# A change to a kernel

A Trainium2 kernel in raw Bass. Each change is traced through the code before it is run; then its result is given, and at the end why.

## The inputs

From the reference program:

~~~python
kernel_name = 'mk_xattn_ffn_d1_seqx_r4_2b3bef'
~~~

The reference program's inputs, by name, type and shape:

~~~text
x: float32 [8, 512, 512]
ctx_2048: float32 [8, 1601, 512]
L0_xattn_wq: float32 [512, 512]
L0_xattn_bq: float32 [512]
L0_xattn_wkv: float32 [1024, 512]
L0_xattn_bkv: float32 [1024]
L0_xattn_wp: float32 [512, 512]
L0_xattn_bp: float32 [512]
L0_ffn_w_gate: float32 [512, 8]
L0_ffn_wi_0: float32 [8, 512, 256]
L0_ffn_wi_1: float32 [8, 512, 256]
L0_ffn_wo: float32 [8, 256, 512]
~~~

## The kernel

This version passes the check below. Parts that the changes do not touch are left out, as marked.

~~~python
import itertools
from contextlib import ExitStack, contextmanager
import concourse.bass as bass
from concourse import mybir
F32 = mybir.dt.float32
F16 = mybir.dt.float16
BF16 = mybir.dt.bfloat16
I32 = mybir.dt.int32
U32 = mybir.dt.uint32
ALU = mybir.AluOpType
ACT = mybir.ActivationFunctionType
AX = mybir.AxisListType
P = 128
B, N, C = 8, 512, 512
M = 1601
H, DH = 16, 32
E, TOPK, FF = 8, 2, 256
CC = C // P
QT = N // P
HB = P // DH
NBLK = H // HB
# ... lines 22 to 26 left out
ROUND = 12582912.0
# ... lines 28 to 32 left out
        def sem(name):
            sems.append(held.enter_context(nc.semaphore(name)))
            return sems[-1]
# ... lines 36 to 42 left out
        self.eng, self.sem, self.n = eng, sem, 0
# ... lines 44 to 76 left out
    done(dve.scalar_tensor_tensor(out=tmp, in0=var, scalar=EPS, in1=tmp, op0=ALU.add, op1=ALU.mult))
# ... lines 78 to 82 left out
GROUPS = -(-KT // GROUP)
SLOTS = HB * GROUPS
UNITS = B * NBLK
# ... lines 86 to 101 left out
TT = B * N // P
TILES = (B * N * TOPK + E * (P - 1)) // P
assert B * N * TOPK % P == 0
# ... lines 105 to 107 left out
    return P if kt < KT - 1 else TAIL
def steps_of(job):
    kind, _, r = job
# ... lines 111 to 117 stand in the diff
QUANT_SLOTS_FIRST = dict(q_round=0, q_ints=1, q_turn=2)
FOLLOWS = {
    "gate": dict(logits=1), "project": dict(y=1, bp_add=2, x_add=6, x2_store=11), "q_project": dict(q_u=1, q_high=4, q_low=5, q_store=8),
    "wp_turn": dict(wp_copy=1), "wp_row": dict(wp_spread=1),
}
FOLLOWS_END = {
    "gate": dict(logits=1), "project": dict(y=1, x2=2, x2_store=3), "turn": dict(turned=1, project=2),
    "xn_turn": dict(xn_copy=1, gate=2), "q_turn": dict(q_turned=1), "q_project": dict(q_u=1, q_high=2, q_low=3, q_store=5),
    "wp_turn": dict(wp_copy=1), "wp_row": dict(wp_spread=1),
}
FIRST, END = -64, LAST + 48
class Plan:
    def __init__(self):
        self.table = {}
        for b in range(B):
            main = b > 0
            at = NBLK * (b - 1) * SLOTS if main else FIRST
# ... lines 135 to 167 left out
        for u in range(UNITS):
# ... lines 169 to 176 left out
            load = [len(group_tiles(s % GROUPS)) for s in range(SLOTS)]
# ... lines 178 to 204 left out
        self.work, self.bank, self.turn, self.finish = {}, {}, {}, {}
# ... lines 206 to 235 left out
    def at(self, name, s):
        return self.table.get((name, s), [])
def attention_pass(nc, k, t):
    plan = Plan()
    with phase(nc) as (block, sem):
# ... lines 241 to 246 left out
        bp_added, x_added = sem("a_bp_added"), [sem(f"a_x_added{n}") for n in range(2)]
        first_in, first_keys = [sem(f"a_first_in{n}") for n in range(CC)], sem("a_first_keys")
        ctx_high, ctx_split = sem("a_ctx_high"), sem("a_ctx_split")
        out_copied, inverted, out_step, out_ready, dve_step = (
            sem("a_" + x) for x in ("out_copied", "inverted", "out_step", "out_ready", "dve_step"))
        x_in = [sem(f"a_x_in{n}") for n in range(2)]
        measured, q_measured, padded = sem("a_measured"), sem("a_q_measured"), sem("a_padded")
        rounded, o_ints, biased, x2_ready, rooted, centred, xn_high, xn_low = (
            sem("a_" + x) for x in ("rounded", "o_ints", "biased", "x2_ready", "rooted", "centred", "xn_high", "xn_low"))
        x2_out = [sem(f"a_x2_out{m}") for m in range(QT)]
        xn_out = [sem(f"a_xn_out{n}") for n in range(2)]
# ... lines 258 to 260 left out
        q_out = [sem(f"a_q_out{n}") for n in range(2)]
        scaled = sem("a_scaled")
        first_split = sem("a_first_split")
        biases_in, rows_in, biases, gate_high, kv_in, kv_high, kv_low = (
            sem("a_" + x) for x in ("biases_in", "rows_in", "biases", "gate_high", "kv_in", "kv_high", "kv_low"))
# ... lines 266 to 271 left out
        wq_raw, wp_raw = t["o_full"]
        sx_diag, wp_diag = (t["x_in"][n][:, :].rearrange("p (t n) -> p t n", t=QT) for n in range(2))
# ... lines 274 to 277 left out
        def wait_x2(eng, b, m):
            if b + 1 < B:
                eng.wait_ge(x_added[m % 2], 16 * ((b * QT + m) // 2 + 1))
            else:
                eng.wait_ge(x2_ready, m + 1)
# ... lines 283 to 291 left out
        def wait_freed(eng, job):
            eng.wait_ge(free[plan.bank[job]], plan.turn[job] + 1)
# ... lines 294 to 297 left out
        def token_rows(a, b, m):
            return a[(b * QT + m) * P:(b * QT + m + 1) * P, :]
# ... lines 300 to 312 left out
        def stack_keys(eng, u, h, heads, landed):
            wait_freed(eng, ("k", u, 2 + h))
            a, e = STACK_CUTS[h], STACK_CUTS[h + 1]
            for j in heads:
                for s in range(TERMS):
                    eng.dma_start(t["k_stack"][u % 2][s * DH:(s + 1) * DH, j, a:e],
                                  t["k_parts"][j * DH:(j + 1) * DH, s % 2, a:e]).then_inc(landed, 16)
        def wait_keys(eng, u, h):
            by_pool = TERMS * HB // 2 if u % 2 == 0 and h == 0 else 0
            eng.wait_ge(keys_in[h][u % 2], 16 * (TERMS * HB * (u // 2 + 1) - by_pool))
# ... lines 323 to 332 left out
        def _(sp):
            def load_queries(v):
                sp.wait_ge(q_out[v % 2], 32 * (v // 2 + 1))
# ... lines 336 to 338 left out
                for s in range(TERMS):
                    sp.dma_start(t["q_stack"][v % 2][s * DH:(s + 1) * DH, :, :],
                                 t["q_t"][1 if s == 2 else 0, kb, :, b * N:(b + 1) * N]
                                 .rearrange("(j d) n -> d j n", d=DH)).then_inc(queries_in[v % 2], 16)
            for s in range(FIRST, END):
                for b, _ in plan.at("q_load", s):
                    if b >= 1:
                        for n in range(2):
                            sp.wait_ge(q_out[n], 32 * (NBLK // 2) * b)
# ... lines 348 to 367 left out
                for b, _ in plan.at("sx_load", s):
                    sp.wait_ge(sx_out, 16 * b)
                    wait_freed(sp, ("q_project", b - 1, NBLK - 1))
                    sp.dma_start(t["sx_row"][:, :],
                                 t["sx"][b * N:(b + 1) * N][None, :].to_broadcast([P, N])).then_inc(sx_in, 16)
                for b, kb in plan.at("q_store", s):
                    i = b * NBLK + kb
                    sp.wait_ge(q_low, i + 1)
                    sp.dma_start(t["q_t"][:, kb, :, b * N:(b + 1) * N].rearrange("s p n -> p s n"),
                                 t["q_parts"][i % 2][:, :, :]).then_inc(q_out[i % 2], 16)
                    sp.dma_start(t["q_full"][kb, :, b * N:(b + 1) * N], t["xm"][:, kb, :]).then_inc(q_out[i % 2], 16)
                for b, m in plan.at("q_flip", s):
                    i = b * QT + m
                    sp.wait_ge(q_ints, i + 1)
                    if m == 0:
                        wait_freed(sp, ("q_project", b - 1, NBLK - 1))
                    sp.dma_start_transpose(t["xq_t"][:, :, m * P:(m + 1) * P], t["xq"][:, :]).then_inc(xq_flipped, 16)
                for b, m in plan.at("flip", s):
                    i = b * QT + m
                    sp.wait_ge(o_ints, i + 1)
                    if i >= 1:
                        wait_freed(sp, ("project", (i - 1) // QT, (i - 1) % QT))
                    sp.dma_start_transpose(t["oq_t"][:, :, :], t["oq"][:, :]).then_inc(o_flipped, 16)
                for b, m in plan.at("xn_flip", s):
                    i = b * QT + m
                    sp.wait_ge(xn_low, i + 1)
                    if i >= 2:
                        wait_freed(sp, ("gate", (i - 2) // QT, (i - 2) % QT))
# ... lines 396 to 406 stand in the diff
                for b, m in plan.at("xn_store", s):
                    i = b * QT + m
                    sp.wait_ge(xn_low, i + 1)
                    sp.dma_start(token_rows(t["xn"], b, m),
                                 t["xn_parts"][i % 2][:, :, :].rearrange("p s c -> p (s c)").bitcast(F32)).then_inc(xn_out[i % 2], 16)
            for n in range(2):
                sp.wait_ge(xn_out[n], 16 * B * QT // 2)
        @block.tensor
        def _(pe):
# ... lines 416 to 430 left out
            def begin(job):
                if plan.turn[job] >= 1:
                    pe.wait_ge(freed(job), plan.turn[job])
            def project_keys(job, m):
# ... lines 435 to 438 left out
                if m == 0:
# ... lines 440 to 442 left out
                    wait_split(pe, CC * (4 * (u // NBLK) + r + 1))
# ... lines 444 to 472 left out
            def project_outputs(job):
# ... lines 474 to 477 left out
                else:
                    wait_freed(pe, ("turn", b, m))
# ... lines 480 to 605 left out
        def _(act):
            def exponentials(s):
# ... lines 608 to 615 left out
                act.activation(t["p"][s % NP][0:r, 0:len(tiles) * N], t["ps_s"][s % 2][0:r, 0:len(tiles) * N],
                               ACT.Exp, scale=float(DH) ** -0.5 / WSCALE).then_inc(shifted, 1)
            def keys_high(u, r):
# ... lines 619 to 626 left out
                act.activation(t["k_parts"][:, 0, a:e], bank(("k", u, r))[:, 0:e - a], ACT.Identity,
                               bias=t["bk"][:, u % NBLK:u % NBLK + 1]).then_inc(highs, 1)
            def values_high(u, r):
# ... lines 630 to 633 left out
                act.copy(t["v"][u % 2][:, tiles[0]:tiles[-1] + 1, :, :].rearrange("p t h c -> p (t h) c")[:, :, 0:DH],
                         bank(("v", u, r))[:, 0:len(tiles) * P].rearrange("p (t d) -> p t d", d=DH)).then_inc(highs, 1)
            def copy_out(head):
                v, j = head // HB, head % HB
                act.wait_ge(used, GROUPS * (head + 1))
                if j == 0 and v >= 2:
                    act.wait_ge(out_ready, v - 1)
                act.copy(t["o_sums"][v % 2][:, j, :, :],
                         t["ps_o"][:, 0:QT * VC].rearrange("p (q c) -> p q c", q=QT)).then_inc(out_copied, 1)
            def context_high(b, n):
# ... lines 644 to 650 left out
                if b >= 1 and c == 0:
                    wait_matmuls(act, ("v", NBLK * b - 1, r))
# ... lines 653 to 658 left out
            def weight_ints(n, raw, rounded, ints):
                act.wait_ge(rounded, 1)
                for half in range(2):
                    act.activation(w_q[n][half][:, :, :], raw[:, 2 * half:2 * half + 2, :], ACT.Identity,
                                   bias=t["unround"][:, 0:1]).then_inc(ints, 1)
# ... lines 664 to 667 left out
            for s in range(FIRST, END):
                for _ in plan.at("kv_high_k", s):
                    split_high(0)
                for _ in plan.at("kv_high_v", s):
                    split_high(1)
                    act.dma_start(t["bv_row"][:, :], t["bkv"][C:2 * C][None, :].to_broadcast([P, C])).then_inc(rows_in, 16)
                    act.dma_start(t["bp_row"][:, :], t["bp"][None, :].to_broadcast([P, C])).then_inc(rows_in, 16)
                for _ in plan.at("wq_ints", s):
                    weight_ints(0, wq_raw, wq_rounded, wq_ints)
                for _, half in plan.at("wp_ints", s):
                    act.wait_ge(wp_rounded, 1)
                    act.activation(w_q[1][half], wp_raw[:, 2 * half:2 * half + 2, :], ACT.Identity,
                                   bias=t["unround"][:, 0:1]).then_inc(wp_ints, 1)
# ... lines 681 to 690 left out
                for b, m in plan.at("q_centre", s):
                    wait_rooted(act, b)
                    act.activation(t["xm"][:, m, :], t["xm"][:, m, :], ACT.Identity,
                                   bias=t["q_nmean"][:, m:m + 1]).then_inc(q_centred, 1)
                for b, m in plan.at("q_round", s):
                    act.wait_ge(q_scaled, 2 * b + 2)
                    act.activation(t["xm"][:, m, :], t["xm"][:, m, :], ACT.Identity, bias=t["toround"][:, 0:1],
                                   scale=t["q_mul"][:, m:m + 1]).then_inc(q_rounded, 1)
                for b, m in plan.at("q_ints", s):
# ... lines 700 to 705 left out
                    act.activation(t["xq"][:, :], t["xm"][:, m, :], ACT.Identity,
                                   bias=t["unround"][:, 0:1]).then_inc(q_ints, 1)
# ... lines 708 to 712 left out
                for b, kb in plan.at("q_high", s):
                    i = b * NBLK + kb
                    wait_freed(act, ("q_project", b, kb))
                    if i >= 2:
                        act.wait_ge(q_out[i % 2], 32 * (i // 2))
# ... lines 718 to 723 stand in the diff
                for b, m in plan.at("ints", s):
                    i = b * QT + m
                    act.wait_ge(rounded, i + 1)
                    if i > QT * (B - 1):
                        wait_matmuls(act, ("turn", B - 1, m - 1))
                    elif i >= 1:
                        act.wait_ge(o_flipped, 16 * i)
                    act.activation(t["oq"][:, :], t["o_full"][b % 2][:, m, :], ACT.Identity,
                                   bias=t["unround"][:, 0:1]).then_inc(o_ints, 1)
                for b, m in plan.at("turned", s):
                    i = b * QT + m
                    job = ("turn", b, m)
                    wait_matmuls(act, job)
                    if i >= 1:
                        wait_matmuls(act, ("project", (i - 1) // QT, (i - 1) % QT))
# ... lines 739 to 744 stand in the diff
                                   bias=t["nmean"][:, m:m + 1]).then_inc(centred, 1)
                for b, m in plan.at("high", s):
                    i = b * QT + m
                    act.wait_ge(centred, i + 1)
                    if i < 2:
                        wait_matmuls(act, ("wp_turn", 0, 1))
                    if i >= 2:
                        act.wait_ge(xn_out[i % 2], 16 * (i // 2))
                        if i - 2 < QT * (B - 1):
                            act.wait_ge(xn_flipped[i % 2], 16 * (i // 2))
                        else:
                            wait_matmuls(act, ("xn_turn", B - 1, m - 2))
                    act.activation(t["xn_parts"][i % 2][:, 0, :], t["o_full"][b % 2][:, m, :], ACT.Identity,
                                   scale=t["rstd"][:, m:m + 1]).then_inc(xn_high, 1)
# ... lines 759 to 767 left out
        def _(dve):
# ... lines 769 to 784 left out
            def values_low(u, r):
# ... lines 786 to 789 left out
                dve.tensor_tensor(v[:, :, DH:2 * DH],
                                  bank(job)[:, 0:len(tiles) * P].rearrange("p (t d) -> p t d", d=DH),
                                  v[:, :, 0:DH], ALU.subtract).then_inc(freed(job), 1)
            def invert(v):
                dve.wait_ge(out_copied, HB * (v + 1))
                dve.reciprocal(t["o_inv"][:, v, :, :], t["o_sums"][v % 2][:, :, :, 2 * DH]).then_inc(inverted, 1)
            def guess_inverse(var, v, rstd):
                done(dve.tensor_scalar(v, var, EPS, None, ALU.add))
                return dve.tensor_scalar(rstd.bitcast(I32), v.bitcast(I32), -0.5, float(0x5F3759DF), ALU.mult, ALU.add)
# ... lines 799 to 804 left out
            def weight_scale(n, raw, loaded, rounded):
# ... lines 806 to 814 left out
                dve.tensor_scalar(raw[:, :, :], raw[:, :, :], -QMAX, ROUND, ALU.max, ALU.add).then_inc(rounded, 1)
# ... lines 816 to 823 left out
            for s in range(FIRST, END):
# ... lines 825 to 858 left out
                for _ in plan.at("wp_round", s):
                    dve.tensor_scalar(wp_raw[:, :, :], wp_raw[:, :, :], -QMAX, ROUND, ALU.max,
# ... lines 861 to 866 left out
                for _ in plan.at("wp_spread", s):
                    job = ("wp_row", 0, 0)
# ... lines 869 to 872 left out
                for u, r in plan.at("k_ends", s):
                    keys_low(u, r)
                for u, r in plan.at("v_ends", s):
# ... lines 876 to 881 stand in the diff
                for b, _ in plan.at("q_aggregate", s):
                    if b >= 1:
                        wait_rooted(dve, b - 1)
# ... lines 885 to 889 left out
                    guess = guess_inverse(t["q_mv"][:, :, 1], t["q_var"][:, :], t["q_rstd"][:, :])
                    if b >= 1:
                        guess.then_inc(q_measured, 1)
                    else:
                        done(guess)
                        done(dve.tensor_scalar(t["q_nmean"][:, :], t["q_mv"][:, :, 0], -1.0, None, ALU.mult))
                        r, rstd = t["tmp"][:, :], t["q_rstd"][:, :]
                        for n in range(3):
                            done(dve.tensor_tensor(r, rstd, rstd, ALU.mult))
                            done(dve.tensor_tensor(r, r, t["q_var"][:, :], ALU.mult))
                            done(dve.tensor_scalar(r, r, -0.5, 1.5, ALU.mult, ALU.add))
                            last = dve.tensor_tensor(rstd, rstd, r, ALU.mult)
# ... lines 902 to 908 left out
                for b, _ in plan.at("q_scales", s):
# ... lines 910 to 913 left out
                    done(dve.tensor_tensor(t["tmp"][:, :], t["q_amax"][:, :], t["q_rstd"][:, :], ALU.mult))
# ... lines 915 to 920 left out
                    dve.tensor_tensor(t["q_mul"][:, :], t["tmp"][:, :], t["q_rstd"][:, :], ALU.mult).then_inc(q_scaled, 1)
# ... lines 922 to 927 left out
                for b, kb in plan.at("q_u", s):
# ... lines 929 to 932 left out
                    dve.scalar_tensor_tensor(out=t["xm"][:, kb, :], in0=bank(job)[:, :], scalar=t["sq"][:, kb:kb + 1],
                                             in1=t["sx_row"][:, :], op0=ALU.mult, op1=ALU.mult).then_inc(freed(job), 1)
                for b, kb in plan.at("q_low", s):
                    i = b * NBLK + kb
                    dve.wait_ge(q_high, i + 1)
                    dve.scalar_tensor_tensor(out=t["q_parts"][i % 2][:, 1, :], in0=t["xm"][:, kb, :],
                                             scalar=t["bq"][:, kb:kb + 1], in1=t["q_parts"][i % 2][:, 0, :],
                                             op0=ALU.add, op1=ALU.subtract).then_inc(q_low, 1)
                for b, m in plan.at("amax", s):
                    dve.wait_ge(out_ready, NBLK * (b + 1))
                    done(dve.tensor_reduce(t["o_amax"][:, m:m + 1], t["o_full"][b % 2][:, m, :], AX.X, ALU.max,
                                           apply_absolute_value=True))
                for b, _ in plan.at("scales", s):
                    done(dve.tensor_scalar(t["so"][:, :], t["o_amax"][:, :], 1.0 / QMAX, 1e-8, ALU.mult, ALU.max))
                    if b >= 1:
# ... lines 948 to 959 stand in the diff
                for b, _ in plan.at("aggregate", s):
                    mv = t["moments"][:, b * QT:(b + 1) * QT, :]
                    for m in range(QT):
                        last = dve.bn_aggr(mv[:, m, :], t["st"][:, QT + m, :])
# ... lines 964 to 973 stand in the diff
                                             op0=ALU.mult, op1=ALU.subtract).then_inc(xn_low, 1)
                for b, m in plan.at("logits", s):
                    job = ("gate", b, m)
# ... lines 977 to 981 left out
        def _(pool):
            out_done = Steps(pool, out_step)
            def normalise(v):
                b, kb = v // NBLK, v % NBLK
                sums, out = t["o_sums"][v % 2], t["o_full"][b % 2][:, :, kb * P:(kb + 1) * P]
                heads = out.rearrange("p q (j d) -> p j q d", d=DH)
                pool.wait_ge(out_copied, HB * (v + 1))
                if kb == 0 and b >= 2:
                    pool.wait_ge(xn_low, QT * (b - 1))
                out_done(pool.tensor_tensor(heads, sums[:, :, :, 0:DH], sums[:, :, :, DH:2 * DH], ALU.add))
                pool.wait_ge(inverted, v + 1)
                out_done(pool.tensor_tensor(heads, heads, t["o_inv"][:, v, :, :, None].to_broadcast([P, HB, QT, DH]),
                                            ALU.mult))
                pool.tensor_tensor(out, out, t["bv_row"][:, None, kb * P:(kb + 1) * P].to_broadcast([P, QT, P]),
                                   ALU.add).then_inc(out_ready, 1)
# ... lines 997 to 1006 left out
            for s in range(FIRST, END):
                if s == 0:
                    pool.wait_ge(rows_in, 32)
# ... lines 1010 to 1012 left out
                for u, h in plan.at("stack", s):
                    if u == 0 and h == 0:
                        stack_keys(pool, u, h, range(HB // 2, HB), first_keys)
                for b, n in plan.at("context", s):
# ... lines 1017 to 1020 left out
                    if ahead < B * 4 * CC:
                        load_context(pool, ahead // (4 * CC), ahead % (4 * CC), ctx_in)
                for b, _ in plan.at("q_norm", s):
                    if b == 0:
                        continue
                    pool.wait_ge(q_measured, b)
                    if b >= 1:
                        pool.wait_ge(q_centred, b * QT)
                        pool.wait_ge(q_scaled, 2 * b)
# ... lines 1030 to 1035 stand in the diff
                        pool.wait_ge(xn_low, b * QT)
# ... lines 1037 to 1043 stand in the diff
                                   accum_op=ALU.add).then_inc(bp_added, 16)
                for b, m in plan.at("x_add", s):
                    pool.wait_ge(bp_added, 16 * (b * QT + m + 1))
                    pool.dma_start(t["o_full"][b % 2][:, m, :], token_rows(t["x"], b, m),
# ... lines 1048 to 1060 stand in the diff
        t = dict(t)
        t["ctx"] = sb("ctx", [P, 2, CC, KT * P], F16)
        t["ctx_raw"] = [sb(f"ctx_raw{n}", [P, 512]) for n in range(NRAW)]
        t["v"] = [sb(f"v{n}", [P, KT, HB, VC], F16) for n in range(2)]
        t["k_stack"] = [sb(f"k_stack{n}", [TERMS * DH, HB, M], F16) for n in range(2)]
# ... lines 1066 to 1068 left out
        t["q_stack"] = [sb(f"q_stack{n}", [TERMS * DH, HB, N], F16) for n in range(2)]
        t["o_sums"] = [sb(f"o_sums{n}", [P, HB, QT, VC]) for n in range(2)]
        t["o_full"] = [sb(f"o_full{n}", [P, QT, C]) for n in range(2)]
        t["oq"], t["oq_t"] = sb("oq", [P, C], BF16), sb("oq_t", [P, CC, P], BF16)
        t["x_in"] = [sb(f"x_in{n}", [P, C]) for n in range(2)]
        t["xn_parts"] = [sb(f"xn_parts{n}", [P, 2, C], F16) for n in range(2)]
        t["xn_t"] = [sb(f"xn_t{n}", [P, 2, CC, P], F16) for n in range(2)]
        t["xm"], t["xq"], t["xq_t"] = sb("xm", [P, QT, C]), sb("xq", [P, C], BF16), sb("xq_t", [P, CC, N], BF16)
# ... lines 1077 to 1089 left out
def judge_range(nc, k, t):
    with ExitStack() as held, phase(nc) as (block, sem):
# ... lines 1092 to 1095 left out
        step, ready, summed = sem("j_step"), sem("j_ready"), sem("j_summed")
        @block.vector
        def _(dve):
# ... lines 1099 to 1109 left out
            dve.tensor_reduce(fit[:, :], worst[:, :], AX.X, ALU.min).then_inc(ready, 1)
# ... lines 1111 to 1113 left out
        def _(pe):
            pe.wait_ge(ready, 1)
            pe.matmul(ps[0:1, 0:1], fit[:, :], k["ones"][:, 0:1], start=True, stop=True).then_inc(summed, 1)
def attention_with_maximum(nc, k, t):
    ROUNDS = [range(0, 8), range(8, KT)]
    with ExitStack() as held:
# ... lines 1120 to 1135 left out
        with nc.Fori(0, B) as b, nc.Fori(0, NBLK) as kb, phase(nc) as (block, sem):
# ... lines 1137 to 1144 left out
            def _(sp):
# ... lines 1146 to 1150 left out
                sp.dma_start(bv[:, :], t["bkv"][bass.ds(kb * P + C, P)][None, :].to_broadcast([P, P])).then_inc(loaded, 16)
# ... lines 1152 to 1154 left out
                sp.wait_ge(biased, 1)
# ... lines 1156 to 1209 left out
            def _(dve):
# ... lines 1211 to 1244 left out
                dve.tensor_tensor(out[:, :, :], out[:, :, :], bv[:, None, :].to_broadcast([P, QT, P]),
                                  ALU.add).then_inc(biased, 1)
def project_outputs(nc, k, t):
    with ExitStack() as held:
        sb = lambda name, shape, dt=F32: sbuf(nc, held, "u_" + name, shape, dt)
        o, xin, x2 = ([sb(f"{x}{n}", [P, QT, C]) for n in range(2)] for x in ("o", "xin", "x2"))
# ... lines 1251 to 1256 left out
        st, mv = sb("st", [P, QT, 6]), sb("mv", [P, QT, 2])
        so = [sb(f"so{n}", [P, QT]) for n in range(2)]
        amax, inv, std, rstd, tmp, shift = (sb(n, [P, QT]) for n in ("amax", "inv", "std", "rstd", "tmp", "shift"))
# ... lines 1260 to 1263 left out
        with nc.Fori(0, B // ROUNDS) as i, phase(nc) as (block, sem):
# ... lines 1265 to 1269 left out
            o_in, x_in, x2_out, xn_out = (
                [sem(f"u_{x}{n}") for n in range(2)] for x in ("o_in", "x_in", "x2_out", "xn_out"))
            @block.sync
            def _(sp):
                rows = lambda a, n: a[bass.ds(i * (ROUNDS * N) + n * N, N), :].rearrange("(t p) c -> p t c", p=P)
                def load(n):
                    if n >= 2:
                        sp.wait_ge(quantized, n - 1)
                        sp.wait_ge(x2_ready, QT * (n - 1))
                    sp.dma_start(o[n % 2][:, :, :], rows(t["o"], n)).then_inc(o_in[n % 2], 16)
                    sp.dma_start(xin[n % 2][:, :, :], rows(t["x"], n)).then_inc(x_in[n % 2], 16)
                load(0)
                load(1)
                for n in range(ROUNDS):
                    sp.wait_ge(x2_ready, QT * (n + 1))
                    sp.dma_start(rows(t["x2"], n), x2[n % 2][:, :, :]).then_inc(x2_out[n % 2], 16)
# ... lines 1286 to 1290 left out
                for n in range(2):
                    sp.wait_ge(x2_out[n], 16 * ROUNDS // 2)
                    sp.wait_ge(xn_out[n], 16 * ROUNDS // 2)
            @block.gpsimd
            def _(pool):
                def add_bias(n):
                    pool.wait_ge(x_in[n % 2], 16 * (n // 2 + 1))
                    pool.tensor_tensor(xin[n % 2][:, :, :], xin[n % 2][:, :, :],
                                       t["bp_row"][:, None, :].to_broadcast([P, QT, C]), ALU.add).then_inc(biased, 1)
                add_bias(0)
                for n in range(ROUNDS):
                    pool.wait_ge(biased, n + 1)
                    if n >= 2:
                        pool.wait_ge(x2_out[n % 2], 16 * (n // 2))
                        pool.wait_ge(normed, n - 1)
                    for m in range(QT):
                        pool.wait_ge(scaled, QT * n + m + 1)
                        pool.tensor_tensor(x2[n % 2][:, m, :], y[:, m, :], xin[n % 2][:, m, :],
                                           ALU.add).then_inc(x2_ready, 1)
# ... lines 1310 to 1315 left out
            def _(act):
# ... lines 1317 to 1322 left out
                for n in range(ROUNDS):
                    if n + 1 < ROUNDS:
                        copy_integers(n + 1)
                    act.wait_ge(measured, n + 1)
                    act.activation(std[:, :], mv[:, :, 1], ACT.Sqrt, bias=k["eps"][:, 0:1]).then_inc(rooted, 1)
# ... lines 1328 to 1345 left out
            def _(dve):
                done = Steps(dve, step)
                def quantize(n):
# ... lines 1349 to 1358 left out
                    dve.tensor_scalar(oq[n % 2][:, :, :], o[n % 2][:, :, :], ROUND, None, ALU.subtract).then_inc(quantized, 1)
# ... lines 1360 to 1367 left out
                for n in range(ROUNDS):
                    if n + 1 < ROUNDS:
                        quantize(n + 1)
                    for m in range(QT):
                        dve.wait_ge(projected, QT * n + m + 1)
                        if n >= 1 and m == 0:
                            dve.wait_ge(x2_ready, QT * n)
# ... lines 1375 to 1379 left out
                    for m in range(QT):
                        dve.wait_ge(x2_ready, QT * n + m + 1)
# ... lines 1382 to 1385 left out
                    last.then_inc(measured, 1)
                    dve.wait_ge(rooted, n + 1)
# ... lines 1388 to 1392 left out
            def _(pe):
                def project(n):
# ... lines 1395 to 1439 left out
PIECES = 3
NW = 4
ON_VECTOR = (3, 13, 14, 15, 16, 17, 18)
ON_TENSOR = [i for i in range(PIECES * E) if i not in ON_VECTOR]
# ... lines 1444 to 1446 left out
def route(nc, k, t):
    with ExitStack() as held, phase(nc) as (block, sem):
# ... lines 1449 to 1456 left out
        def wait_read(eng, i):
            if i in ON_VECTOR:
                eng.wait_ge(split_vector, ON_VECTOR.index(i) + 1)
            else:
                eng.wait_ge(subtracted, ON_TENSOR.index(i) + 1)
# ... lines 1462 to 1497 left out
        before = sb("before", [P, P])
# ... lines 1499 to 1532 left out
        def _(act):
# ... lines 1534 to 1536 left out
            def low_piece(j):
                act.wait_ge(subtracted, j + 1)
                act.copy(weight_piece(ON_TENSOR[j], 1), ps_low[j % 2][:, :, :]).then_inc(split_tensor, 1)
            ready = iter(range(len(ON_TENSOR)))
            def pieces(first, last):
                for i in range(first, last):
                    high_piece(i)
                    if i in ON_TENSOR and ON_TENSOR.index(i) >= 1:
                        low_piece(next(ready))
            act.wait_ge(made, 1)
            act.copy(lane[:, :, :], lane_i[:, :, :].to_broadcast([P, P, 2]))
            act.copy(number[:, :, :], number_i[:, :, :].to_broadcast([P, TILES, 2])).then_inc(spread, 1)
            pieces(0, 3)
            act.wait_ge(gap_ready, 1)
            act.activation(ratio[:, :], gap[:, :], ACT.Exp, scale=1.0 / WSCALE).then_inc(ratio_ready, 1)
            pieces(3, 13)
            for c in range(TOPK):
                act.wait_ge(tile_ready, TOPK)
                act.activation(mark(c, 0), tile_hot[c], ACT.Identity,
                               scale=row_1[:, 0:1]).then_inc(marked[c], 1)
            pieces(13, PIECES * E)
            for j in ready:
                low_piece(j)
        @block.tensor
        def _(pe):
            def subtract(j):
                i = ON_TENSOR[j]
# ... lines 1564 to 1579 left out
            for c in range(TOPK):
                pe.wait_ge(marked[c], 2)
                for n in range(TT):
                    last = pe.matmul(ps_table[:, 0:VALUES * TILES], lane_hot[c][:, n // 2, :, n % 2],
                                     marks[c][:, n // 2, :, :, n % 2].rearrange("p v q -> p (v q)"),
                                     start=(c == 0 and n == 0), stop=(c == TOPK - 1 and n == TT - 1))
                if c == TOPK - 1:
                    last.then_inc(listed, 1)
                for j in (range(12, 14) if c == 0 else range(14, len(ON_TENSOR))):
                    subtract(j)
        @block.vector
        def _(dve):
            done = Steps(dve, step)
            lows = iter(ON_VECTOR)
            def low_pieces(count):
                flat = lambda a: a.rearrange("p a b -> p (a b)")
                for i in itertools.islice(lows, count):
                    dve.wait_ge(high, i + 1)
                    dve.scalar_tensor_tensor(out=flat(weight_piece(i, 1)), in0=flat(raw[i % NW][:, :, :]),
                                             scalar=WSCALE, in1=flat(weight_piece(i, 0)), op0=ALU.mult,
                                             op1=ALU.subtract).then_inc(split_vector, 1)
# ... lines 1601 to 1671 left out
            def over(a, count):
                return a.rearrange("p (h two) -> p h two", two=2)[:, :, None, :].to_broadcast([P, TT // 2, count, 2])
            def along(a, count):
                return a[:, None, :, :].to_broadcast([P, TT // 2, count, 2])
# ... lines 1676 to 1689 left out
                                  ALU.mult).then_inc(marked[c], 1)
            done(dve.tensor_tensor(passed[:, :, :], tile_f[:, :, None].to_broadcast([1, TILES, E]),
                                   starts[0:1, None, :].to_broadcast([1, TILES, E]), ALU.is_ge))
            done(dve.tensor_reduce(of_tile[:, :], passed[:, :, :], AX.X, ALU.add))
            done(dve.tensor_scalar(of_tile[:, :], of_tile[:, :], -1.0, None, ALU.add))
            dve.tensor_copy(t["expert_of"][:, :], of_tile[:, :])
            low_pieces(len(ON_VECTOR))
            dve.wait_ge(listed, 1)
            done(dve.tensor_copy(table[:, :, :].rearrange("p v q -> p (v q)"), ps_table[:, 0:VALUES * TILES]))
            dve.tensor_tensor(t["slot_weight"][:, :], table[:, 2, :], table[:, 3, :], ALU.add)
            dve.tensor_scalar(empty[:, :], table[:, 0, :], 0.0, None, ALU.is_equal)
            done(dve.scalar_tensor_tensor(out=token[:, :], in0=table[:, 1, :], scalar=float(P), in1=table[:, 0, :],
                                          op0=ALU.mult, op1=ALU.add))
# ... lines 1703 to 1708 left out
            done(dve.scalar_tensor_tensor(out=partner[:, :], in0=partner[:, :], scalar=float(-P), in1=empty[:, :],
                                          op0=ALU.add, op1=ALU.max))
            dve.tensor_copy(t["partners"][:, :], partner[:, :])
            dve.scalar_tensor_tensor(out=t["targets"][:, :], in0=token[:, :], scalar=-1.0, in1=empty[:, :],
                                     op0=ALU.add, op1=ALU.max)
            done(dve.tensor_scalar(t["slot_weight"][:, :], t["slot_weight"][:, :], 1.0 / WSCALE, None, ALU.mult))
NX = 6
NY = 4
NZ = 5
NR = 3
BEHIND = 6
ADDED = 4
def run_experts(nc, k, t):
    with ExitStack() as held, phase(nc) as (block, sem):
# ... lines 1723 to 1728 left out
        it = [sb(f"it{n}", [P, 2, MB, P], F16) for n in range(2)]
# ... lines 1730 to 1736 left out
        x_in = [sem(f"f_x_in{n}") for n in range(NX)]
# ... lines 1738 to 1745 left out
        def _(pool):
            def gather(n):
                if n >= NX:
                    pool.wait_ge(begun, n - NX + 1)
                pool.indirect_dma_start(
                    out=xs[n % NX][:, :], out_offset=None, in_=t["xr"][:, :],
                    in_offset=bass.IndirectOffsetOnAxis(ap=t["slots"][:, n:n + 1], axis=0)).then_inc(x_in[n % NX], 16)
# ... lines 1753 to 1762 left out
            def scatter(n):
                pool.wait_ge(added, n + 1)
                pool.indirect_dma_start(
                    out=t["out"][:, :], out_offset=bass.IndirectOffsetOnAxis(ap=t["targets"][:, n:n + 1], axis=0),
                    in_=z[n % NZ][:, :], in_offset=None,
                    bounds_check=B * N - 1, oob_is_err=False).then_inc(z_out[n % NZ], 16)
# ... lines 1769 to 1785 left out
        def _(pe):
            def turn_x(n):
                pe.wait_ge(x_in[n % NX], 16 * (n // NX + 1))
# ... lines 1789 to 1966 left out
~~~

## The check

Each version is built for the chip and then run in the instruction-level simulator with its race detector on. The run must end, and the outputs must be finite and agree with the reference within bounds. A version can fail by a data race, a semaphore race, a deadlock, NaN or inf, wrong values, a read of memory that it has not written, or a refusal by the build. The simulator fills memory that was never written with NaN and refuses most reads of bytes that still belong to an earlier tile.

## Change 1, to the kernel above

~~~diff
--- before.py
+++ after.py
@@ -111,7 +111,7 @@
     width = KEY_CUTS[r + 1] - KEY_CUTS[r] if kind == "k" else P
     return [width] * (TERMS * CC * (1 if kind == "k" else len(RANGE_TILES[r])))
 OUT_SLOTS = dict(round=0, ints=3, flip=4, project=10, stats=24)
-OUT_SLOTS_END = dict(load=0, bias=4, round=0, ints=1, turn=2, stats=8)
+OUT_SLOTS_END = dict(load=-40, bias=-30, round=0, ints=1, turn=2, stats=8)
 NORM_SLOTS = dict(centre=0, high=1, low=2, xn_flip=4, xn_store=6, gate=16)
 NORM_SLOTS_END = dict(centre=0, high=1, low=2, xn_turn=3, xn_store=3)
 QUANT_SLOTS = dict(q_round=0, q_ints=3, q_flip=4)
@@ -396,11 +396,10 @@
                     sp.dma_start_transpose(t["xn_t"][i % 2][:, :, :, :].rearrange("p s c n -> p (s c) n"),
                                            t["xn_parts"][i % 2][:, :, :].rearrange("p s c -> p (s c)")).then_inc(xn_flipped[i % 2], 16)
                 for b, m in plan.at("load", s):
-                    if m >= 2:
-                        sp.wait_ge(x2_ready, m - 1)
-                    else:
-                        wait_freed(sp, ("wp_row", 0, 0))
-                    sp.dma_start(t["x_in"][m % 2][:, :], token_rows(t["x"], b, m)).then_inc(x_in[m % 2], 16)
+                    if m == 0:
+                        for n in range(2):
+                            sp.wait_ge(q_out[n], 32 * (NBLK // 2) * B)
+                    sp.dma_start(t["xm"][:, m, :], token_rows(t["x"], b, m)).then_inc(x_in[m % 2], 16)
                 for b, m in plan.at("x2_store", s):
                     wait_x2(sp, b, m)
                     sp.dma_start(token_rows(t["x2"], b, m), t["o_full"][b % 2][:, m, :]).then_inc(x2_out[m], 16)
@@ -718,6 +717,8 @@
                     act.activation(t["q_parts"][i % 2][:, 0, :], t["xm"][:, kb, :], ACT.Identity,
                                    bias=t["bq"][:, kb:kb + 1]).then_inc(q_high, 1)
                 for b, m in plan.at("round", s):
+                    if b == B - 1:
+                        continue
                     act.wait_ge(scaled, b + 1)
                     act.activation(t["o_full"][b % 2][:, m, :], t["o_full"][b % 2][:, m, :], ACT.Identity,
                                    bias=t["toround"][:, 0:1], scale=t["o_mul"][:, m:m + 1]).then_inc(rounded, 1)
@@ -739,6 +740,8 @@
                     act.copy(t["oq_t"][:, :, :],
                              bank(job)[:, :].bitcast(BF16)[:, 0:C].rearrange("p (c n) -> p c n", c=CC)).then_inc(freed(job), 1)
                 for b, m in plan.at("centre", s):
+                    if b == B - 1:
+                        continue
                     act.wait_ge(rooted, b + 1)
                     act.wait_ge(x2_out[m], 16 * (b + 1))
                     act.activation(t["o_full"][b % 2][:, m, :], t["o_full"][b % 2][:, m, :], ACT.Identity,
@@ -876,6 +879,17 @@
                     values_low(u, r)
                 if s > LAG + 2 and (s - LAG - 2) % SLOTS == 0 and s <= LAST + LAG + 2:
                     invert((s - LAG - 2) // SLOTS - 1)
+                for v, _ in plan.at("normalise", s):
+                    if v == UNITS - 1:
+                        sums, out = t["o_sums"][v % 2], t["o_full"][(B - 1) % 2][:, :, (NBLK - 1) * P:NBLK * P]
+                        heads = out.rearrange("p q (j d) -> p j q d", d=DH)
+                        dve.wait_ge(rows_in, 32)
+                        done(dve.tensor_tensor(heads, sums[:, :, :, 0:DH], sums[:, :, :, DH:2 * DH], ALU.add))
+                        dve.wait_ge(inverted, v + 1)
+                        done(dve.tensor_tensor(heads, heads, t["o_inv"][:, v, :, :, None].to_broadcast([P, HB, QT, DH]),
+                                               ALU.mult))
+                        dve.tensor_tensor(out, out, t["bv_row"][:, None, (NBLK - 1) * P:NBLK * P].to_broadcast([P, QT, P]),
+                                          ALU.add).then_inc(out_ready, 1)
                 for b, m in plan.at("q_stats", s):
                     dve.wait_ge(q_in, 16 * (b + 1))
                     done(dve.bn_stats(t["st"][:, m, :], t["xm"][:, m, :]))
@@ -948,12 +962,21 @@
                         dve.wait_ge(rounded, b * QT)
                     dve.reciprocal(t["o_mul"][:, :], t["so"][:, :]).then_inc(scaled, 1)
                     dve.wait_ge(scaled, b + 1)
+                for b, m in plan.at("round", s):
+                    if b == B - 1:
+                        dve.tensor_scalar(t["o_full"][b % 2][:, m, :], t["o_full"][b % 2][:, m, :], t["o_mul"][:, m:m + 1],
+                                          ROUND, ALU.mult, ALU.add).then_inc(rounded, 1)
                 for b, m in plan.at("y", s):
                     job = ("project", b, m)
                     wait_matmuls(dve, job)
                     dve.scalar_tensor_tensor(out=t["o_full"][b % 2][:, m, :], in0=bank(job)[:, :],
                                              scalar=t["so"][:, m:m + 1], in1=t["sp_row"][:, :], op0=ALU.mult,
                                              op1=ALU.mult).then_inc(freed(job), 1)
+                for b, m in plan.at("x2", s):
+                    wait_freed(dve, ("project", b, m))
+                    dve.wait_ge(biased, m + 1)
+                    dve.tensor_tensor(t["o_full"][b % 2][:, m, :], t["o_full"][b % 2][:, m, :], t["xm"][:, m, :],
+                                      ALU.add).then_inc(x2_ready, 1)
                 for b, m in plan.at("stats", s):
                     wait_x2(dve, b, m)
                     done(dve.bn_stats(t["st"][:, QT + m, :], t["o_full"][b % 2][:, m, :]))
@@ -964,10 +987,31 @@
                     done(last)
                     if b >= 1:
                         dve.wait_ge(xn_high, b * QT)
-                    guess_inverse(mv[:, :, 1], t["var"][:, :], t["rstd"][:, :]).then_inc(measured, 1)
+                    guess = guess_inverse(mv[:, :, 1], t["var"][:, :], t["rstd"][:, :])
+                    if b < B - 1:
+                        guess.then_inc(measured, 1)
+                    else:
+                        done(guess)
+                        done(dve.tensor_scalar(t["nmean"][:, :], mv[:, :, 0], -1.0, None, ALU.mult))
+                        r, rstd = t["tmp"][:, :], t["rstd"][:, :]
+                        for n in range(3):
+                            done(dve.tensor_tensor(r, rstd, rstd, ALU.mult))
+                            done(dve.tensor_tensor(r, r, t["var"][:, :], ALU.mult))
+                            done(dve.tensor_scalar(r, r, -0.5, 1.5, ALU.mult, ALU.add))
+                            last = dve.tensor_tensor(rstd, rstd, r, ALU.mult)
+                            if n < 2:
+                                done(last)
+                        last.then_inc(rooted, 1)
+                for b, m in plan.at("centre", s):
+                    if b == B - 1:
+                        dve.wait_ge(rooted, b + 1)
+                        dve.wait_ge(x2_out[m], 16 * (b + 1))
+                        dve.tensor_scalar(t["o_full"][b % 2][:, m, :], t["o_full"][b % 2][:, m, :], t["nmean"][:, m:m + 1],
+                                          None, ALU.add).then_inc(centred, 1)
                 for b, m in plan.at("low", s):
                     i = b * QT + m
                     dve.wait_ge(rooted, b + 1)
+                    dve.wait_ge(centred, i + 1)
                     dve.wait_ge(xn_high, i + 1)
                     dve.scalar_tensor_tensor(out=t["xn_parts"][i % 2][:, 1, :], in0=t["o_full"][b % 2][:, m, :],
                                              scalar=t["rstd"][:, m:m + 1], in1=t["xn_parts"][i % 2][:, 0, :],
@@ -1030,6 +1074,8 @@
                     out_done(pool.tensor_scalar(t["q_nmean"][:, :], t["q_mv"][:, :, 0], -1.0, None, ALU.mult))
                     inverse_std(t["q_var"][:, :], t["q_rstd"][:, :]).then_inc(q_rooted, 1)
                 for b, _ in plan.at("norm", s):
+                    if b == B - 1:
+                        continue
                     mv = t["moments"][:, b * QT:(b + 1) * QT, :]
                     pool.wait_ge(measured, b + 1)
                     if b >= 1:
@@ -1037,7 +1083,8 @@
                     out_done(pool.tensor_scalar(t["nmean"][:, :], mv[:, :, 0], -1.0, None, ALU.mult))
                     inverse_std(t["var"][:, :], t["rstd"][:, :]).then_inc(rooted, 1)
                 for v, _ in plan.at("normalise", s):
-                    normalise(v)
+                    if v < UNITS - 1:
+                        normalise(v)
                 for b, m in plan.at("bp_add", s):
                     wait_freed(pool, ("project", b, m))
                     pool.dma_start(t["o_full"][b % 2][:, m, :], t["bp"][None, :].to_broadcast([P, C]),
@@ -1048,13 +1095,7 @@
                                    accum_op=ALU.add).then_inc(x_added[m % 2], 16)
                 for b, m in plan.at("bias", s):
                     pool.wait_ge(x_in[m % 2], 16 * (m // 2 + 1))
-                    pool.tensor_tensor(t["x_in"][m % 2][:, :], t["x_in"][m % 2][:, :], t["bp_row"][:, :],
-                                       ALU.add).then_inc(biased, 1)
-                for b, m in plan.at("x2", s):
-                    wait_freed(pool, ("project", b, m))
-                    pool.wait_ge(biased, m + 1)
-                    pool.tensor_tensor(t["o_full"][b % 2][:, m, :], t["o_full"][b % 2][:, m, :], t["x_in"][m % 2][:, :],
-                                       ALU.add).then_inc(x2_ready, 1)
+                    pool.tensor_tensor(t["xm"][:, m, :], t["xm"][:, m, :], t["bp_row"][:, :], ALU.add).then_inc(biased, 1)
 def attention(nc, k, t):
     with ExitStack() as held:
         sb = lambda name, shape, dt=F32: sbuf(nc, held, "a_" + name, shape, dt)
~~~

### Trace

1. The hunks in order.
 - `OUT_SLOTS_END`: `load` 0 to -40, `bias` 4 to -30.
 - SP `load`: drops `x2_ready, m - 1` and the `wp_row` wait. At m == 0 it waits for all of `q_out`. It writes `xm[:, m, :]` and increments `x_in[m % 2]`.
 - Act `round` and `centre`: skip b = 7.
 - DVE: takes `normalise` of v = 31 (`o_sums[1]`, `o_full[1]`, `out_ready`).
 - DVE: takes `round` (`rounded`), `x2` (`x2_ready`), the inverse root (`rooted`) and `centre` (`centred`) for b = 7. `low` gains a wait on `centred`.
 - Pool: skips `norm` of b = 7 and `normalise` of 31. `bias` works on `xm`, and `x2` is removed.

2. Is `load` too early for its own wait? SP waits for `32 * (NBLK // 2) * B` = 32 * 2 * 8 = 512 on each `q_out`. Each parity gets 16 stores pairs of 32, which is 512. If the last `q_store` stood later in SP's program, SP would hang. Batch 7's queries must be stored before `load_queries` for units 28 to 31, four units of `SLOTS` before the end. M = 1601 gives KT = 13, and a unit is `HB * GROUPS` slots with HB = 4, so the last query store should stand well ahead of an output phase moved 40 slots up. The placing lines are left out; nothing printed makes a cycle.

3. Who still uses `xm` when x lands? `q_high` reads it on Act and `q_low` on DVE; `q_store` waits `q_low` and reads `xm[:, kb, :]` by DMA into `q_full`. The full 512 covers both DMAs of every store, four kb each batch. The query load of an eighth batch does not exist. The four x loads write disjoint rows m. The data side of `xm` is ordered.

4. Does DVE's `normalise(31)` read complete sums? It waits only `inverted, v + 1` after its first add. `invert(31)` on the same DVE queue begins with `dve.wait_ge(out_copied, HB * (v + 1))` = 128 and is printed before the new block in a slot, so the first add follows it if the slots keep that order. `rows_in` 32 covers `bv_row`. The columns are 384 to 511 of `o_full[1]`; Pool's v = 30 writes 256 to 383, disjoint. Among the older readers of `o_full[1]` (b = 5) are Act's `high`, awaited by DVE through `xn_high`, and the x2 store, awaited before `centre`. All operands are SBUF and legal on DVE.

5. Can two engines' increments of `out_ready` be confused? Pool gives 31, DVE one. Act's `copy_out` waits at most v - 1 = 30 for v = 31. DVE's increment follows `out_copied` 128, which follows Act's passing 30. `amax` for b = 7 waits 32, needing both. No wait can be met by the wrong one.

6. `rounded`, `rooted`, `centred` change producer at b = 7. Before `scaled` 8 DVE waits `rounded` 28, so Act's increments are complete. Before `rooted` 8 it waits `xn_high` 28, and Act's `high` of index 27 follows `centred` 28 and hence `rooted` 7. DVE's `rooted` then makes 8 and `centred` 29 to 32. Each is closed by a wait already present. `nmean` and `rstd` are rewritten after the same `xn_high` 28.

7. The DVE chain within b = 7: `round` reads `o_mul` after the self wait `scaled, b + 1`, and `o_full` after `done` of `amax`. `x2` waits `freed` of project, which the `y` write increments, and `biased, m + 1`. `stats` waits `x2_ready, m + 1`. `centre` waits `rooted` and `x2_out[m]` 128, and `low` waits `centred, i + 1`. Each same-engine read has a semaphore. The Newton steps use `done` between them.

8. Now `x_in`. SP issues four DMAs: m = 0 and m = 2 both `.then_inc(x_in[0], 16)`, m = 1 and m = 3 both on `x_in[1]`. Pool waits `x_in[m % 2], 16 * (m // 2 + 1)`: 16 for m = 0, 16 for m = 1, 32 for m = 2, 32 for m = 3.

9. What keeps load 2 from starting before Pool has passed the wait of 16 for m = 0? Formerly it was `sp.wait_ge(x2_ready, 1)`: the add for m = 0 followed `biased` 1, which followed `x_in[0]` at 16. That wait has gone. The new wait stands only under `if m == 0`, on `q_out`, and says nothing about `x_in`. Load 2 can be issued while load 0 is in flight.

10. Does anything else hold it? The bias slot is 10 after the load slot of its m, so with tiles spaced a few slots apart SP reaches load 2 before Pool reaches bias 0. Other SP waits between them would have to depend on load 0's landing or on Pool's bias 0. The spacing of tiles is left out, but no printed line gives such a dependence, and different `q_out` values are already satisfied.

11. The effect: the Trainium skill's DMA page says a DMA's 16 is made of separate engine completions, and that with two DMAs in flight on one semaphore the wait can pass before the first has fully landed. Parts of load 2's 16 can fill Pool's wait for 16, and Pool would add `bp_row` onto rows of `xm[:, 0, :]` still arriving. Issue order from SP gives no completion order. The same holds for m = 1 and 3 on `x_in[1]`.

12. Weighing: the engine hand-offs close, and `xm` reuse is covered by the 512 counts. The open place is `x_in`, two unordered DMA increments on each semaphore under a wait for the first. A detector of ambiguous increments should meet it at load 2 or the bias wait, before any wrong number is compared. The forecast is a semaphore race; the related data race on `xm` is the consequence and ranks second.

Verdict before the run: it fails with a semaphore race (chance of passing: 7 in 100).

### Result

The version failed with a semaphore race.

~~~text
SemaphoreRace: Pool (I-35919) waits for semaphore $136 a_x_in0 >= 16, which can be met by SP (I-1556) (incremented it to 16) and also by SP (I-1560) (incremented it to 32): on hardware the wait may pass after either.
~~~

## Trying a fix

Steps 8 to 11 found it: Pool's a_x_in0 >= 16 is bias 0, I-1556 load 0 and I-1560 load 2. A repair can order load 2 behind load 0's landing, likewise 3 behind 1. SP waiting on x_in itself needs no Pool progress or new semaphore.

~~~diff
--- before.py
+++ after.py
@@ -400,4 +400,6 @@
                         for n in range(2):
                             sp.wait_ge(q_out[n], 32 * (NBLK // 2) * B)
+                    if m >= 2:
+                        sp.wait_ge(x_in[m % 2], 16 * (m // 2))
                     sp.dma_start(t["xm"][:, m, :], token_rows(t["x"], b, m)).then_inc(x_in[m % 2], 16)
                 for b, m in plan.at("x2_store", s):
~~~

Load 2's increments now follow the full 16 of load 0, the same increments that Pool's wait counts, so that wait is unambiguous even if Pool reaches it late; loads 3 and 1 are alike. The SP wait depends only on an already issued DMA and adds no cycle. The remaining risk is a fault hidden behind this one, in the moved DVE work or in left-out users of xm or tmp. The printed hand-offs close, so a pass is likely. Chance of passing: 84 in 100.

The patched version passed the check.

The patch cures the fault: with loads 2 and 3 held behind the full counts of loads 0 and 1, the check passes (not run on a chip). It gives up the overlap of two loads on one semaphore, but SP still need not wait for Pool. A semaphore for each of the `QT` loads, changed at `x_in`, `load` and `bias`, would keep that overlap. No run tested the moved slots or any DVE hunk alone.

## Why change 1 failed

The rule comes from the detector: where two DMAs' increments share a semaphore, an increment that a wait for at least a count did not count must be ordered after the wait, or after the increments that it counted. Before the change `sp.wait_ge(x2_ready, m - 1)` gave the first order, through Pool's `biased`.

A chip could be harmed (not run). Pool could add `bp_row` to stale parts of `xm[:, 0, :]`.

The trace in hindsight. The forecast was right. Steps 8 and 9 decided it: waits of 16, 16, 32, 32 on two semaphores, and the lost `x2_ready` wait.

Step 3 has one false phrase: "The query load of an eighth batch does not exist". With B = 8 the eighth batch is b = 7, and the wait for 512 counts its stores; the absent batch is b = 8. Step 2 speaks loosely of "an output phase moved 40 slots up": in `OUT_SLOTS_END` only `load` moves by 40 and `bias` by 34, while `round`, `ints`, `turn` and `stats` stay.

Steps 2, 4 and 10 rested partly on slot placement in left-out lines. The patched version keeps the 512 waits, the moved slots and DVE's `normalise`, so its pass supports steps 2 and 4. The message settles step 10. The data race on `xm` that step 12 ranked second did not show once the loads on a shared semaphore were ordered.

To carry over. When a change drops a wait from a loop of DMA loads whose semaphores are reused by `m % 2`, check whether the dropped wait was what kept the next load on the same semaphore behind the consumer's earlier wait, or behind the full count of the earlier load. Either order is enough. A new wait that guards only the destination buffer does not replace it.
